# A change to a kernel

A Trainium2 kernel in Tile for eight cores. Each change is traced through the code before it is run; then its result is given, and at the end why.

## The inputs

From the reference program:

~~~python
kernel_name = 'mk_conv_seq_d1_conv_nchw512_3e84c6'
def setup_float32(seed: int = 0):
    np.random.seed(seed)
    _w = jnp.asarray
    def _rec_inputs():
        import jax
        import jax.numpy as jnp
        _gk = jax.random.key(0)
        x = -0.0001732 + 1 * jax.random.normal(jax.random.fold_in(_gk, 1), (4, 512, 48, 48), jnp.float32)
        return x
    x = _rec_inputs()
    def _L0_conv_setup():
        import math
        import jax, jax.numpy as jnp
        import numpy as np
        EPS = 1e-05
        NUM_GROUPS = 32
        def _group_norm(x, scale, bias):
            b, c, h, w = x.shape
            xr = x.reshape(b, NUM_GROUPS, c // NUM_GROUPS, h, w)
            mean = xr.mean(axis=(2, 3, 4), keepdims=True)
            var = xr.var(axis=(2, 3, 4), keepdims=True)
            xn = ((xr - mean) * jax.lax.rsqrt(var + EPS)).reshape(b, c, h, w)
            return xn * scale[None, :, None, None] + bias[None, :, None, None]
        key = jax.random.key(0)
        ks = jax.random.split(key, 4)
        B, C, H, W = (4, 512, 48, 48)
        return {'x': jax.random.normal(ks[0], (B, C, H, W), dtype=jnp.float32), 'gn_scale': jnp.ones((C,), dtype=jnp.float32), 'gn_bias': jnp.zeros((C,), dtype=jnp.float32), 'qkv_w': jax.random.normal(ks[1], (3 * C, C), dtype=jnp.float32) * (1.0 / math.sqrt(C)), 'qkv_b': jnp.zeros((3 * C,), dtype=jnp.float32), 'proj_w': jax.random.normal(ks[2], (C, C), dtype=jnp.float32) * (1.0 / math.sqrt(C)), 'proj_b': jnp.zeros((C,), dtype=jnp.float32), 'num_heads': 8}
    _L0_conv_all = _L0_conv_setup()
    _L0_conv_in = {k: v for k, v in _L0_conv_all.items() if k in ('gn_scale', 'gn_bias', 'qkv_w', 'qkv_b', 'proj_w', 'proj_b', )}
    del _L0_conv_all
    return {
        "x": x,
        "L0_conv_gn_scale": _L0_conv_in["gn_scale"],
        "L0_conv_gn_bias": _L0_conv_in["gn_bias"],
        "L0_conv_qkv_w": _L0_conv_in["qkv_w"],
        "L0_conv_qkv_b": _L0_conv_in["qkv_b"],
        "L0_conv_proj_w": _L0_conv_in["proj_w"],
        "L0_conv_proj_b": _L0_conv_in["proj_b"],
    }
def setup_inputs():
    return {k: jnp.asarray(v).astype(jnp.bfloat16) for k, v in setup_float32(0).items()}
~~~

## The kernel

This version passes the check below.

~~~python
import numpy as np
from concourse import mybir
import concourse.bass as bass
from concourse.libnrt import PhysicalAddress, get_dma_mask_from_physical, logical_to_physical_core_id
from concourse.masks import make_identity
BF = mybir.dt.bfloat16
F16 = mybir.dt.float16
F32 = mybir.dt.float32
I32 = mybir.dt.int32
I16 = mybir.dt.int16
ACT = mybir.ActivationFunctionType
ALU = mybir.AluOpType
ET = mybir.EngineType
AX = mybir.AxisListType
T = 1152
NT = T // 128
CHUNKS = [(0, 256), (256, 256), (512, 256), (768, 256), (1024, 128)]
VW = 65
KV = T + NT * 2 * VW
SCALE = float(np.float16(1.0 / np.sqrt(np.sqrt(64.0)))) ** 2
GROUP = [list(range(8))]
def input_shard_spec():
    return {"x": (("core_a", "core_b"), None, "hbm", None)}
def _phys(arm, rank):
    lg = arm.logical - arm.logical % 8 + rank
    return logical_to_physical_core_id(lg, arm.node_id_4 & 1, trn_type="TRN2")
def _route(arm, rank, engines=16):
    me, to = arm.pa.phys, _phys(arm, rank)
    free = get_dma_mask_from_physical(me, to)
    mine = [e for e in range(16) if free >> e & 1][:engines]
    pa = PhysicalAddress.from_phys(to)
    return dict(pid=pa.pnc, routing_id=pa.rid, dma_engine_mask=sum(1 << e for e in mine)), len(mine)
def kernel(tc, ins, outs):
    nc = tc.nc
    x_in = ins["x"][0].rearrange("(ct p) h w -> p ct (h w)", p=128)
    gsc, gbi = ins["L0_conv_gn_scale"], ins["L0_conv_gn_bias"]
    qkv_w, qkv_b = ins["L0_conv_qkv_w"], ins["L0_conv_qkv_b"]
    proj_w, proj_b = ins["L0_conv_proj_w"], ins["L0_conv_proj_b"]
    out = outs[0]
    import contextlib
    with contextlib.ExitStack() as es:
        P = lambda name, bufs: es.enter_context(tc.sbuf_pool(name=name, bufs=bufs))
        cst = P("cst", 1)
        wpool = P("wnat", 3)
        ppool = P("pexp", 13)
        npool = P("norm", 2)
        spool = P("small", 1)
        apool = P("aT", 3)
        S_ps = es.enter_context(tc.psum_pool(name="S", bufs=2))
        F_ps = es.enter_context(tc.psum_pool(name="F", bufs=1))
        A_ps = es.enter_context(tc.psum_pool(name="A", bufs=1))
        x_sb = cst.tile([128, 4, T], BF, name="x_sb")
        xn = cst.tile([128, 4, T], BF, name="xn")
        wT = [cst.tile([128, 4, 384], BF, name=f"wT{h}") for h in range(4)]
        pT = cst.tile([128, 4, 512], BF, name="pT")
        q_sb = [cst.tile([128, T], F16, name=f"q{h}") for h in range(4)]
        kv_own = [cst.tile([128, KV], F16, name=f"kvo{h}") for h in range(4)]
        kv_par = [cst.tile([128, KV], F16, name=f"kvp{h}") for h in range(4)]
        SENDS = [(4, w) for _, w in CHUNKS[:4]] + [(2, CHUNKS[4][1])] * 2
        recv = [cst.tile([128, 7, n * w], BF, name=f"recv{g}") for g, (n, w) in enumerate(SENDS)]
        stat = cst.tile([128, 8], F32, name="stat")
        stat_par = cst.tile([128, 8], F32, name="stat_par")
        ident = cst.tile([128, 128], BF, name="ident")
        G = cst.tile([128, 128], F32, name="G")
        vecs = cst.tile([128, 32], F32, name="vecs")
        vb = cst.tile([128, 512], BF, name="vb")
        rows = cst.tile([20, 128], BF, name="rows")
        colf = cst.tile([128, 20], F32, name="colf")
        ok_i = cst.tile([1, 1], I32, name="ok_i")
        ok_m = cst.tile([128, 1], I16, name="ok_m")
        cc = es.enter_context(tc.collective(
            replica_groups=GROUP, sems=11,
            shared_outs=[stat_par[:]] + [t[:] for t in kv_par] + [t[:] for t in recv]))
        sems = cc.sems
        w_view = qkv_w.rearrange("(s h p) c -> p h s c", s=3, h=4, p=128)
        pw_view = proj_w.rearrange("(o p) c -> p o c", p=128)
        for ct in range(4):
            nc.sync.dma_start(out=x_sb[:, ct, :], in_=x_in[:, ct, :])
        wn = [None] * 4
        def load_w(h):
            wn[h] = wpool.tile([128, 3, 512], BF, name=f"wn{h}", tag="wn")
            if h > 1:
                nc.gpsimd.tensor_copy(wn[h][:, 0, 0:1], stat_par[:, 0:1])
            nc.sync.dma_start(out=wn[h][:], in_=w_view[:, h])
        load_w(0)
        nc.sync.dma_start(out=rows[0:4, :], in_=gsc.rearrange("(c p) -> c p", p=128))
        nc.sync.dma_start(out=rows[4:8, :], in_=gbi.rearrange("(c p) -> c p", p=128))
        nc.sync.dma_start(out=rows[8:16, :], in_=qkv_b[0:1024].rearrange("(c p) -> c p", p=128))
        nc.sync.dma_start(out=rows[16:20, :], in_=proj_b.rearrange("(c p) -> c p", p=128))
        nc.sync.dma_start(out=vb[:], in_=qkv_b[1024:1536].rearrange("(o c) -> o c", o=1).broadcast_to([128, 512]))
        load_w(1)
        pwn = wpool.tile([128, 4, 512], BF, name="pwn", tag="pwn", bufs=1)
        ones_r = spool.tile([1, 128], F32, name="ones_r")
        nc.vector.memset(ones_r[:], 1.0)
        halves = spool.tile([128, 2], BF, name="halves")
        nc.vector.memset(halves[:], 0.0)
        nc.vector.memset(halves[0:64, 0:1], 1.0)
        nc.vector.memset(halves[64:128, 1:2], 1.0)
        one = spool.tile([128, 1], F32, name="one")
        nc.vector.memset(one[:], 1.0)
        seen = spool.tile([128, 2, 1], F32, name="seen")
        warm = spool.tile([128, 1], F32, name="warm")
        nc.scalar.activation(out=warm[:], in_=one[:], func=ACT.Sqrt)
        make_identity(nc, ident[:])
        nc.gpsimd.memset(G[:], 1.0 / 32.0)
        Gv = G[:].rearrange("p (g c) -> p g c", c=16)
        nc.gpsimd.affine_select(out=Gv, in_=Gv, compare_op=ALU.is_ge, fill=0.0, base=0,
                                pattern=[[-16, 8], [0, 16]], channel_multiplier=1)
        nc.gpsimd.affine_select(out=Gv, in_=Gv, compare_op=ALU.is_ge, fill=0.0, base=15,
                                pattern=[[16, 8], [0, 16]], channel_multiplier=-1)
        for h in range(4):
            ones = kv_own[h][:, T:].rearrange("p (j d) -> p j d", d=VW)[:, :, 64:65]
            nc.gpsimd.memset(ones, 1.0)
        bn = spool.tile([128, 4, 3, 6], F32, name="bn")
        junk = spool.tile([128, T], BF, name="junk")
        acc = spool.tile([128, 2], F32, name="acc")
        sq = spool.tile([128, 4], F32, name="sq")
        st = stat[:].rearrange("p (c k) -> p c k", k=2)
        nc.scalar.activation(out=junk[:], in_=x_sb[:, 1, :], func=ACT.Identity, accum_out=acc[:, 0:1])
        nc.scalar.activation(out=junk[:], in_=x_sb[:, 1, :], func=ACT.Square, accum_out=acc[:, 1:2])
        for ct in (0, 2, 3):
            for c in range(3):
                nc.vector.bn_stats(out=bn[:, ct, c, :], in_=x_sb[:, ct, c * 384:(c + 1) * 384])
            nc.vector.bn_aggr(out=st[:, ct, :], in_=bn[:, ct])
            nc.vector.scalar_tensor_tensor(out=st[:, ct, 1:2], in0=st[:, ct, 0:1], scalar=st[:, ct, 0:1],
                                           in1=st[:, ct, 1:2], op0=ALU.mult, op1=ALU.add)
        nc.gpsimd.tensor_scalar(out=st[:, 1, :], in0=acc[:], scalar1=1.0 / T, scalar2=0.0, op0=ALU.mult, op1=ALU.add)
        def send_pair(dst, src, sem):
            for arm in tc.SwitchCoreId([ET.Pool], n=128):
                r, n = _route(arm, arm.logical % 8 ^ 1)
                assert n == 16
                cc.remote_dma(dst, src, remote_sem=sem, **r)
            cc.wait_inc(sem, 16, acquire=[dst])
        send_pair(stat_par[:], stat[:], sems[0])
        load_w(2)
        load_w(3)
        nc.gpsimd.tensor_copy(pwn[:, 0, 0:1], stat_par[:, 0:1])
        nc.sync.dma_start(out=pwn[:], in_=pw_view)
        def bank_pair(dt=F32, n=512):
            return [F_ps.tile([128, n], dt, name=f"F{b}", tag=f"F{b}")[:] for b in range(2)]
        def s_pair(dt=F32, n=512):
            t = S_ps.tile([128, 2, n], dt, name="S", tag="S")
            return [t[:, b, :] for b in range(2)]
        def normalize(ct, lo, n, eng):
            o, i_ = xn[:, ct, lo:lo + n], x_sb[:, ct, lo:lo + n]
            if eng is nc.scalar:
                nc.scalar.activation(out=o, in_=i_, func=ACT.Identity, scale=ga[:, ct:ct + 1], bias=gb[:, ct:ct + 1])
            else:
                eng.tensor_scalar(out=o, in0=i_, scalar1=ga[:, ct:ct + 1], scalar2=gb[:, ct:ct + 1],
                                  op0=ALU.mult, op1=ALU.add)
        with tc.manual_schedule(engines={ET.PE, ET.Activation}):
            TR = 66.0
            def w_fill(h, copies, pair=bank_pair):
                st = {}
                def tr(k):
                    if k == 0:
                        st["ps"] = pair(BF, 1024)
                    for ct in range(4):
                        o = k % 2 * 512 + ct * 128
                        nc.tensor.transpose(st["ps"][k // 2][:, o:o + 128], wn[h][:, k, ct * 128:(ct + 1) * 128], ident[:])
                    if k == 2:
                        for i, copy in enumerate(copies):
                            copy(wT[h][:, :, i * 128:(i + 1) * 128],
                                 st["ps"][i // 2][:, i % 2 * 512:i % 2 * 512 + 512].rearrange("p (c o) -> p c o", c=4))
                return [(4 * TR + 200, lambda k=k: tr(k)) for k in range(3)]
            def p_fill():
                st = {}
                def tr(ct):
                    if ct == 0:
                        st["ps"] = bank_pair(BF, 1024)
                    for o in range(4):
                        nc.tensor.transpose(st["ps"][ct // 2][:, (ct % 2 * 4 + o) * 128:(ct % 2 * 4 + o + 1) * 128],
                                            pwn[:, o, ct * 128:(ct + 1) * 128], ident[:])
                    if ct % 2:
                        nc.vector.tensor_copy(pT[:, ct - 1:ct + 1, :].rearrange("p c o -> p (c o)"), st["ps"][ct // 2])
                return [(4 * TR + 200, lambda ct=ct: tr(ct)) for ct in range(4)]
            def run(fill):
                for _, fn in fill:
                    fn()
            cps = s_pair(BF, 1024)[0]
            nc.tensor.transpose(cps[:, 0:20], rows[:], ident[0:20, 0:20])
            nc.scalar.copy(colf[:], cps[:, 0:20])
            gam, bet, bqk, pbf = colf[:, 0:4], colf[:, 4:8], colf[:, 8:16], colf[:, 16:20]
            late = []
            run(w_fill(0, [nc.scalar.copy] * 2 + [lambda *a: late.append(a)], s_pair))
            def warm_up(n):
                for _ in range(n):
                    nc.tensor.matmul(wps[0][:, 0:256], lhsT=ident[:], rhs=x_sb[:, 0, 0:256], start=True, stop=True)
            wps = bank_pair()
            warm_up(2)
            gps = A_ps.tile([128, 512], F32, name="av0")
            nc.tensor.matmul(gps[:, 0:8], lhsT=G[:], rhs=stat[:], start=True, stop=False)
            warm_up(1)
            nc.tensor.matmul(gps[:, 0:8], lhsT=G[:], rhs=stat_par[:], start=False, stop=True)
            warm_up(12)
            sm4 = lambda name: spool.tile([128, 4], F32, name=name)
            gm = gps[:, 0:8].rearrange("p (c k) -> p c k", k=2)
            msq, var, sd, rs, ga, mg, nb, gb = map(sm4, ["msq", "var", "sd", "rs", "ga", "mg", "nb", "gb"])
            nc.scalar.activation(out=msq[:], in_=gm[:, :, 0], func=ACT.Square)
            nc.vector.tensor_tensor(out=var[:], in0=gm[:, :, 1], in1=msq[:], op=ALU.subtract)
            nc.vector.tensor_scalar(out=var[:], in0=var[:], scalar1=0.0, scalar2=1e-5, op0=ALU.max, op1=ALU.add)
            nc.scalar.activation(out=sd[:], in_=var[:], func=ACT.Sqrt)
            nc.scalar.activation(out=warm[:], in_=sd[:, 0:1], func=ACT.Exp, scale=-1.0)
            nc.vector.tensor_tensor(out=mg[:], in0=gm[:, :, 0], in1=gam, op=ALU.mult)
            nc.vector.reciprocal(out=rs[:], in_=sd[:])
            nc.vector.tensor_tensor(out=ga[:], in0=rs[:], in1=gam, op=ALU.mult)
            nc.vector.tensor_tensor(out=nb[:], in0=rs[:], in1=mg[:], op=ALU.mult)
            nc.vector.tensor_tensor(out=gb[:], in0=bet, in1=nb[:], op=ALU.subtract)
            for ct in range(4):
                normalize(ct, 0, 256, nc.scalar if ct == 3 else nc.vector)
            for ct in range(4):
                normalize(ct, 512, 640, nc.gpsimd)
            for ct in range(2):
                normalize(ct, 256, 256, nc.vector)
            ROWS = [slice(0, 64), slice(64, 128)]
            paused = set()
            def order(ps):
                with tc.high_priority():
                    nc.vector.tensor_copy(seen[:, 0, :], ps[0][:, 0:1])
                    nc.vector.tensor_copy(seen[:, 1, :], ps[1][:, 0:1])
            def proj_fill(jobs, full=False, act="", pair=bank_pair):
                st = {}
                ops = []
                for flip in range(1 if full else 2):
                    for ct in range(4):
                        for i in range(max(map(len, jobs))):
                            ops.append((ct, flip, i))
                def mm(ct, flip, i):
                    for r in range(2):
                        b = r ^ flip
                        if i >= len(jobs[b]):
                            continue
                        rw, (kind, h, a, n) = slice(0, 128) if full else ROWS[r], jobs[b][i]
                        o = sum(j[3] for j in jobs[b][:i])
                        dst = st["ps"][b][:, o:o + n]
                        if kind == "v":
                            e0 = 256 + (a % 128)
                            lhsT, rhs = xn[rw, ct, a // 128 * 128:a // 128 * 128 + 128], wT[h][rw, ct, e0:e0 + n]
                        else:
                            s0 = 0 if kind == "q" else 128
                            lhsT, rhs = wT[h][rw, ct, s0:s0 + 128], xn[rw, ct, a:a + n]
                        nc.tensor.matmul(dst, lhsT=lhsT, rhs=rhs, start=(ct == 0 and flip == 0 and i == 0),
                                         stop=(ct == 3 and (full or flip == 1)), skip_group_check=True)
                def drain(eng):
                    for b in range(2):
                        o = i = 0
                        while i < len(jobs[b]):
                            kind, h, a, n = jobs[b][i]
                            if kind == "v":
                                m = 1
                                while n == 128 and i + m < len(jobs[b]) and jobs[b][i + m][0] == "v":
                                    m += 1
                                j0, e0, ne = a // 128, a % 128 // 64, n // 64
                                dst = kv_own[h][:, T:].rearrange("p (j e d) -> p j e d", e=2, d=VW)
                                bias = vb[:, h * 128 + a % 128:h * 128 + a % 128 + n]
                                bias = bias.rearrange("p (o e d) -> p o e d", o=1, d=64).broadcast_to([128, m, ne, 64])
                                nc.vector.tensor_tensor(
                                    out=dst[:, j0:j0 + m, e0:e0 + ne, 0:64],
                                    in0=st["ps"][b][:, o:o + m * n].rearrange("p (j e d) -> p j e d", j=m, d=64),
                                    in1=bias, op=ALU.add)
                            else:
                                m = 1
                                si = 0 if kind == "q" else 1
                                dst, src = (q_sb, kv_own)[si][h][:, a:a + n], st["ps"][b][:, o:o + n]
                                bias = bqk[:, si * 4 + h:si * 4 + h + 1]
                                if kind in eng:
                                    nc.scalar.activation(out=dst, in_=src, func=ACT.Identity, bias=bias)
                                else:
                                    nc.vector.tensor_scalar(out=dst, in0=src, scalar1=bias, scalar2=None, op0=ALU.add)
                            o += m * n
                            i += m
                def step(k):
                    if k == 0:
                        st["ps"] = pair()
                    mm(*ops[k])
                    if not full and 2 * (k + 1) == len(ops):
                        order(st["ps"])
                    if k + 1 == len(ops):
                        drain(act)
                def cost(op):
                    ns = [sum(e[3] for e in j) for j in jobs]
                    return 0.0 if op[2] else (sum(ns) if full else max(ns)) * 0.52
                fns = [(cost(ops[k]), lambda k=k: step(k)) for k in range(len(ops))]
                if not full:
                    paused.add(fns[len(ops) // 2 - 1][1])
                return fns
            q = lambda h, a, n: [("q", h, a, n)]
            k_ = lambda h, a, n: [("k", h, a, n)]
            v = lambda h, *js: [("v", h, j * 128, 128) for j in js]
            def send_kv(h):
                send_pair(kv_par[h][:], kv_own[h][:], sems[1 + h])
            units = [(0, c) for c in range(4)] + [(h, c) for h in range(1, 4) for c in range(3)]
            units += [(h, 3) for h in range(1, 4)] + [(h, 4) for h in range(4)]
            unit = {hc: u for u, hc in enumerate(units)}
            P_t, S_t, AV, aT, an_t = {}, {}, {}, {}, {}
            def steps_of(u):
                w = CHUNKS[units[u][1]][1]
                n = 512 // w
                return [(u, list(range(j, min(j + n, 18)))) for j in range(0, 18, n)]
            def kt(h, j):
                t = kv_own[h] if j < NT else kv_par[h]
                return t[:, j % NT * 128:(j % NT + 1) * 128]
            def vt(h, j):
                t = kv_own[h] if j < NT else kv_par[h]
                return t[:, T:].rearrange("p (j e d) -> p j e d", e=2, d=VW)[:, j % NT]
            def QK(st_):
                u, js = st_
                h, c = units[u]
                lo, w = CHUNKS[c]
                s_t = S_t[u, js[0]] = S_ps.tile([128, 2, 512], F32, name="S", tag="S")
                for i, j in enumerate(js):
                    k = kt(h, j)
                    for e, rw in enumerate(ROWS):
                        nc.tensor.matmul(s_t[:, e, i * w:(i + 1) * w], lhsT=k[rw], rhs=q_sb[h][rw, lo:lo + w],
                                         start=True, stop=True, skip_group_check=True)
            def EXP(st_):
                u, js = st_
                n = len(js) * CHUNKS[units[u][1]][1]
                p = P_t[u, js[0]] = ppool.tile([128, 2, 512], BF, name="P")
                nc.scalar.activation(out=p[:, :, 0:n], in_=S_t.pop((u, js[0]))[:, :, 0:n], func=ACT.Exp, scale=SCALE)
            def AVM(st_):
                u, js = st_
                h, c = units[u]
                w = CHUNKS[c][1]
                nt = w // 128
                if js[0] == 0:
                    AV[u] = [A_ps.tile([128, 512], F32, name=f"av{r}") for r in range(2)]
                p = P_t.pop((u, js[0]))
                for i, j in enumerate(js):
                    v = vt(h, j)
                    for e in range(2):
                        for t in range(nt):
                            n = e * nt + t
                            o = i * w + t * 128
                            for r, rw in enumerate(ROWS):
                                nc.tensor.matmul(AV[u][r][:, n * VW:(n + 1) * VW], lhsT=p[rw, e, o:o + 128],
                                                 rhs=v[rw, e, :], start=(j == 0 and n == 0), stop=(j == 17),
                                                 skip_group_check=True)
                if js[-1] == 17:
                    with tc.high_priority():
                        norm(u)
            def norm(u):
                nt = CHUNKS[units[u][1]][1] // 128
                n = 2 * nt
                a0, a1 = AV.pop(u)
                tmp = npool.tile([128, 4 * VW], F32, name="tmp")
                nc.vector.tensor_copy(tmp[:, 0:n * VW], a1[:, 0:n * VW])
                sm = npool.tile([128, 4, VW], F32, name="sm")
                nc.vector.tensor_tensor(out=sm[:, 0:n].rearrange("p n d -> p (n d)"), in0=a0[:, 0:n * VW],
                                        in1=tmp[:, 0:n * VW], op=ALU.add)
                rec = npool.tile([128, 4, 1], F32, name="rec")
                nc.vector.reciprocal(out=rec[:, 0:n], in_=sm[:, 0:n, 64:65])
                an = an_t[u] = npool.tile([128, 2, 2, 64], BF, name="an", bufs=4)
                nc.vector.tensor_tensor(out=an[:, 0:nt].rearrange("p t e d -> p e t d"),
                                        in0=sm[:, 0:n, 0:64].rearrange("p (e t) d -> p e t d", e=2),
                                        in1=rec[:, 0:n].rearrange("p (e t) o -> p e t o", e=2).broadcast_to([128, 2, nt, 64]),
                                        op=ALU.mult)
            def a_fill(hcs, s=False):
                def go():
                    safe = state.get("safe")
                    ps = s_pair(BF, 1024)[0] if s else F_ps.tile([128, 1024], BF, name="F0", tag="F0")[:]
                    o = 0
                    for h, c in hcs:
                        w = CHUNKS[c][1]
                        if c not in aT:
                            aT[c] = apool.tile([128, 4, w], BF, name=f"aT{c}", bufs=1)
                        an = an_t.pop(unit[h, c])
                        for t in range(w // 128):
                            nc.tensor.transpose(ps[:, o + t * 128:o + (t + 1) * 128],
                                                an[:, t].rearrange("p e d -> p (e d)"), ident[:])
                        o += w
                    o = 0
                    for h, c in hcs:
                        w = CHUNKS[c][1]
                        if safe:
                            nc.vector.copy_predicated(out=aT[c][:, h, 0:w], mask=ok_m[:].broadcast_to([128, w]),
                                                      data=ps[:, o:o + w])
                        else:
                            nc.vector.tensor_copy(aT[c][:, h, 0:w], ps[:, o:o + w])
                        o += w
                return [(200 + TR * sum(CHUNKS[c][1] // 128 for _, c in hcs), go)]
            LIMIT = 60.0
            groups = [wn[1 + i // 4][:].rearrange("p s c -> p (s c)")[:, i % 4 * 384:i % 4 * 384 + 384] for i in range(12)]
            sources = [kv[h][:, 0:T] for h in range(4) for kv in (kv_own, kv_par)] + [q_sb[h][:] for h in range(4)]
            def group_sum(i, part=0):
                lo, n = [(0, T), (0, 768), (768, 384)][part]
                o, n = lo // 3, n // 3
                a, b, c = [junk[:, k * n:(k + 1) * n] for k in range(3)]
                add = lambda o, a, b: nc.gpsimd.tensor_tensor(out=o, in0=a, in1=b, op=ALU.add)
                src = sources[i][:, lo:lo + 3 * n]
                nc.gpsimd.tensor_tensor(out=junk[:, 0:3 * n], in0=src, in1=src, op=ALU.mult)
                add(a, a, b)
                add(groups[i][:, o:o + n], a, c)
            def flag_fill():
                st = {}
                def mm(k):
                    if k == 0:
                        st["ps"] = F_ps.tile([128, 512], F32, name="F1", tag="F1")
                    for i in range(18 * k, 18 * k + 18):
                        nc.tensor.matmul(st["ps"][:, 2 * i:2 * i + 2], lhsT=groups[i // 3][:, i % 3 * 128:i % 3 * 128 + 128],
                                         rhs=halves[:], start=True, stop=True, skip_group_check=True)
                    if k == 1:
                        mx = spool.tile([128, 2], F32, name="mx")
                        st["mb"] = spool.tile([128, 2], BF, name="mb")
                        nc.vector.tensor_reduce(out=mx[:, 0:1], in_=st["ps"][:, 0:48], op=ALU.max, axis=AX.X)
                        nc.vector.tensor_reduce(out=mx[:, 1:2], in_=st["ps"][:, 48:72], op=ALU.max, axis=AX.X)
                        nc.vector.tensor_scalar(out=st["mb"][:], in0=mx[:], scalar1=1e30, scalar2=None, op0=ALU.min)
                def go2():
                    mb = st["mb"]
                    ps = F_ps.tile([128, 512], F32, name="F0", tag="F0")
                    for k in range(2):
                        nc.tensor.matmul(ps[0:1, k * 128:k * 128 + 128], lhsT=mb[:, k:k + 1], rhs=ident[:],
                                         start=True, stop=True, skip_group_check=True)
                    top = spool.tile([1, 2], F32, name="top2")
                    okf = st["okf"] = spool.tile([1, 1], F32, name="okf")
                    nc.vector.tensor_reduce(out=top[:], in_=ps[0:1, 0:256].rearrange("p (k t) -> p k t", k=2),
                                            op=ALU.max, axis=AX.X)
                    nc.vector.tensor_scalar(out=top[:, 0:1], in0=top[:, 0:1], scalar1=1e-3, scalar2=None, op0=ALU.max)
                    nc.vector.tensor_scalar(out=okf[:], in0=top[:, 1:2], scalar1=top[:, 0:1], scalar2=(LIMIT / SCALE) ** 2,
                                            op0=ALU.mult, op1=ALU.is_le)
                    nc.vector.tensor_copy(ok_i[:], okf[:])
                def go3():
                    ps = F_ps.tile([128, 512], F32, name="F1", tag="F1")
                    nc.tensor.matmul(ps[:, 0:1], lhsT=ones_r[:], rhs=st["okf"][:], start=True, stop=True)
                    nc.vector.tensor_copy(ok_m[:], ps[:, 0:1])
                return [(18 * 40.0, lambda k=k: mm(k)) for k in range(2)], [(300, go2)], [(200, go3)]
            def slow_softmax(c):
                lo, w = CHUNKS[c]
                pieces = [(kv, a, min(512, T - a)) for kv in (kv_own, kv_par) for a in range(0, T, 512)]
                flat = [wn[i][:].rearrange("p s c -> p (s c)") for i in range(1, 4)]
                def row(transposed, j):
                    if j < 12:
                        return flat[2 * transposed][:, j * 128:j * 128 + 128]
                    j += 6 * transposed - 12
                    return flat[1][:, j * 128:j * 128 + 128]
                for h in range(4):
                    for t in range(w // 128):
                        q0 = lo + t * 128
                        an = npool.tile([128, 2, 64], BF, name="an_s")
                        for e, rw in enumerate(ROWS):
                            def scores(i):
                                kv, a, n = pieces[i]
                                ps = F_ps.tile([128, 512], F32, name=f"F{i % 2}", tag=f"F{i % 2}")
                                nc.tensor.matmul(ps[:, 0:n], lhsT=q_sb[h][rw, q0:q0 + 128], rhs=kv[h][rw, a:a + n],
                                                 start=True, stop=True)
                                return ps[:, 0:n]
                            top = npool.tile([128, 8], F32, name="top")
                            for i in range(6):
                                nc.vector.tensor_reduce(out=top[:, i:i + 1], in_=scores(i), op=ALU.max, axis=AX.X)
                            nc.vector.tensor_reduce(out=top[:, 6:7], in_=top[:, 0:6], op=ALU.max, axis=AX.X)
                            nc.vector.tensor_scalar(out=top[:, 7:8], in0=top[:, 6:7], scalar1=-SCALE, scalar2=None,
                                                    op0=ALU.mult)
                            for i in range(6):
                                sc = scores(i)
                                kv, a, n = pieces[i]
                                for j in range(n // 128):
                                    g = (i // 3) * NT + a // 128 + j
                                    nc.scalar.activation(out=row(0, g), in_=sc[:, j * 128:j * 128 + 128], func=ACT.Exp,
                                                         scale=SCALE, bias=top[:, 7:8])
                            for b in range(3):
                                ps = F_ps.tile([128, 1024], BF, name="F0", tag="F0")
                                for j in range(6):
                                    nc.tensor.transpose(ps[:, j * 128:j * 128 + 128], row(0, 6 * b + j), ident[:])
                                to = flat[2][:, b * 768:b * 768 + 768] if b < 2 else flat[1][:, 768:1536]
                                nc.vector.tensor_copy(to, ps[:, 0:768])
                            ps = F_ps.tile([128, 512], F32, name="F1", tag="F1")
                            for j in range(18):
                                nc.tensor.matmul(ps[:, 0:VW], lhsT=row(1, j), rhs=vt(h, j)[:, e, :],
                                                 start=j == 0, stop=j == 17)
                            nc.vector.reciprocal(out=top[:, 0:1], in_=ps[:, 64:65])
                            nc.vector.tensor_scalar(out=an[:, e, :], in0=ps[:, 0:64], scalar1=top[:, 0:1], scalar2=None,
                                                    op0=ALU.mult)
                        ps = F_ps.tile([128, 1024], BF, name="F0", tag="F0")
                        nc.tensor.transpose(ps[:, 0:128], an[:].rearrange("p e d -> p (e d)"), ident[:])
                        nc.vector.tensor_copy(aT[c][:, h, t * 128:t * 128 + 128], ps[:, 0:128])
            def y_of(c, lo_oc, n):
                lo, w = CHUNKS[c]
                o = 4 * lo + lo_oc * w
                return xn[:].rearrange("p c t -> p (c t)")[:, o:o + n * w]
            GUARDS = [ET.PE, ET.Activation, ET.DVE]
            def guard():
                for c in range(5):
                    if c not in aT:
                        aT[c] = apool.tile([128, 4, CHUNKS[c][1]], BF, name=f"aT{c}", bufs=1)
                ok = nc.values_load(ok_i[:], engines=GUARDS, skip_runtime_bounds_check_because="only compared with zero")
                with tc.If(ok == 0):
                    for c in range(5):
                        slow_softmax(c)
                state["safe"] = True
            lst = {}
            def last_fill(hs):
                c = len(CHUNKS) - 1
                lo, w = CHUNKS[c]
                def go():
                    if 0 in hs:
                        lst["ps"] = bank_pair()
                        for oc in range(4):
                            nc.tensor.matmul(lst["ps"][oc % 2][:, oc // 2 * w:(oc // 2 + 1) * w], lhsT=ident[:],
                                             rhs=x_sb[:, oc, lo:lo + w], start=oc < 2, stop=False, skip_group_check=True)
                    for oc in range(4):
                        for h in hs:
                            nc.tensor.matmul(lst["ps"][oc % 2][:, oc // 2 * w:(oc // 2 + 1) * w],
                                             lhsT=pT[:, h, oc * 128:(oc + 1) * 128], rhs=aT[c][:, h, 0:w],
                                             start=False, stop=h == 3, skip_group_check=True)
                    if 3 in hs:
                        for oc in range(4):
                            o, i = y_of(c, oc, 1), lst["ps"][oc % 2][:, oc // 2 * w:(oc // 2 + 1) * w]
                            if oc % 2:
                                nc.scalar.activation(out=o, in_=i, func=ACT.Identity, bias=pbf[:, oc:oc + 1])
                            else:
                                nc.vector.tensor_scalar(out=o, in0=i, scalar1=pbf[:, oc:oc + 1], scalar2=None, op0=ALU.add)
                return [(200 + (4 * len(hs) + (4 if 0 in hs else 0)) * TR, go)]
            def o_fill(c, ocs, full=False):
                lo, w = CHUNKS[c]
                st = {}
                ops = [(h, flip, i) for flip in range(1 if full else 2) for h in range(4) for i in range(len(ocs) // 2)]
                def step(k):
                    h, flip, i = ops[k]
                    if k == 0:
                        st["ps"] = bank_pair()
                    for r in range(2):
                        b, rw = r ^ flip, slice(0, 128) if full else ROWS[r]
                        oc = ocs[2 * i + b]
                        nc.tensor.matmul(st["ps"][b][:, i * w:(i + 1) * w], lhsT=pT[rw, h, oc * 128:(oc + 1) * 128],
                                         rhs=aT[c][rw, h, 0:w], start=(h == 0 and flip == 0 and i == 0),
                                         stop=(h == 3 and (full or flip == 1)), skip_group_check=True)
                    if not full and 2 * (k + 1) == len(ops):
                        order(st["ps"])
                    if k + 1 == len(ops):
                        for i in range(len(ocs)):
                            nc.vector.scalar_tensor_tensor(
                                out=y_of(c, ocs[i], 1), in0=st["ps"][i % 2][:, i // 2 * w:(i // 2 + 1) * w],
                                scalar=pbf[:, ocs[i]:ocs[i] + 1], in1=x_sb[:, ocs[i], lo:lo + w],
                                op0=ALU.add, op1=ALU.add)
                fns = [(w * 0.52, lambda k=k: step(k)) for k in range(len(ops))]
                paused.add(fns[len(ops) // 2 - 1][1])
                return fns
            def gather(g):
                c, ocs = (g, range(4)) if g < 4 else (4, range(2 * g - 8, 2 * g - 6))
                lo, w = CHUNKS[c]
                sem = sems[5 + g]
                y = y_of(c, ocs[0], len(ocs))
                for arm in tc.SwitchCoreId([ET.Pool, ET.SP], n=512):
                    rank = arm.logical % 8
                    if rank == 0:
                        total = 0
                        for r in range(1, 8):
                            total += bin(get_dma_mask_from_physical(_phys(arm, r), arm.pa.phys)).count("1")
                        cc.wait_inc(sem, total, acquire=[recv[g][:]])
                        for r in range(8):
                            o = out[r // 2].rearrange("(oc p) h w -> p oc (h w)", p=128)
                            o = o[:, ocs[0]:ocs[-1] + 1, r % 2 * T + lo: r % 2 * T + lo + w]
                            src = (y if r == 0 else recv[g][:, r - 1, :]).rearrange("p (oc w) -> p oc w", w=w)
                            nc.sync.dma_start(out=o, in_=src)
                    else:
                        rt, n = _route(arm, 0)
                        cc.remote_dma(recv[g][:, rank - 1, :], y, remote_sem=sem, **rt)
            OWN = 3
            allsteps = [steps_of(u) for u in range(len(units))]
            seq = [allsteps[u][i] for i in range(4) for u in range(OWN)]
            for u in range(OWN):
                seq += allsteps[u][4:]
            for u in range(OWN, len(units)):
                seq += allsteps[u]
            avseq = [s_ for u in range(len(units)) for s_ in allsteps[u]]
            pos = {(s_[0], s_[1][0]): i for i, s_ in enumerate(seq)}
            n = len(seq)
            last = {u: max(i for i, s_ in enumerate(seq) if s_[0] == u) for u in range(len(units))}
            end = {units[u]: last[u] for u in last}
            queue = []
            def at(step, pieces):
                queue.append((step, pieces))
            call = lambda fn, *a: [(0, lambda: fn(*a))]
            def a_pair():
                return [A_ps.tile([128, 512], F32, name=f"av{b}")[:] for b in range(2)]
            at(0, proj_fill([k_(0, 512, 256), k_(0, 768, 256)], True, pair=a_pair))
            at(0, proj_fill([v(0, 0, 1, 2, 3), v(0, 4, 5, 6, 7)], True))
            at(0, proj_fill([k_(0, 1024, 128), v(0, 8)], True, pair=a_pair))
            at(0, call(send_kv, 0))
            at(0, proj_fill([q(0, 768, 256), []], True))
            at(end[0, 3] + 4, a_fill([(0, c) for c in range(4)]))
            for h in range(1, 3):
                at(end[h, 2] + 4, a_fill([(h, c) for c in range(3)]))
            for h in range(1, 4):
                at(0, w_fill(h, [nc.vector.tensor_copy] * 3))
                at(0, proj_fill([q(h, 0, 512), k_(h, 0, 512)]))
                at(0, proj_fill([v(h, 0, 1, 2, 3), v(h, 4, 5, 6, 7)]))
                at(0, proj_fill([k_(h, 512, 512), q(h, 512, 256) + k_(h, 1024, 128) + v(h, 8)]))
                at(0, call(send_kv, h))
                for i in (2 * h - 2, 2 * h - 1):
                    at(0, call(group_sum, i))
            for i in range(8, 12):
                at(0, call(group_sum, i, 1))
            for i in (6, 7):
                at(0, call(group_sum, i))
            at(0, proj_fill([q(0, 1024, 128) + q(1, 768, 384), q(2, 768, 384)]))
            for i in range(8, 11):
                at(0, call(group_sum, i, 2))
            at(0, proj_fill([q(3, 768, 256), q(3, 1024, 128)], True))
            at(0, call(group_sum, 11, 2))
            at(0, p_fill())
            for fill in flag_fill():
                at(0, fill)
            at(0, call(guard))
            for c in range(3):
                t = end[3, c] + 4
                at(t, a_fill([(3, c)]))
                at(t, o_fill(c, [0, 1]))
                at(t, o_fill(c, [2, 3]))
                at(t, call(gather, c))
            at(end[2, 3] + 4, a_fill([(1, 3), (2, 3)]))
            t = end[3, 3] + 3
            at(t, a_fill([(3, 3)]))
            at(t, o_fill(3, [0, 1]))
            at(t, o_fill(3, [2, 3]))
            at(t, call(gather, 3))
            at(end[1, 4] + 4, a_fill([(0, 4), (1, 4)]))
            at(end[2, 4] + 3, a_fill([(2, 4)]))
            at(end[2, 4] + 3, last_fill(range(3)))
            state = {"ops": [], "t": 0, "credit": 0.0}
            def pump(g, budget):
                state["credit"] = min(state["credit"], 350.0) + budget
                while True:
                    if not state["ops"]:
                        nxt = next((e for e in queue if e[0] <= g), None)
                        if nxt is None or (sum(c for c, _ in nxt[1]) and g < state["t"]):
                            return
                        queue.remove(nxt)
                        state["ops"] = list(nxt[1])
                    cost, fn = state["ops"][0]
                    if cost and state["credit"] <= 0:
                        return
                    state["busy"] = state.get("busy", 0) + cost
                    fn()
                    state["credit"] -= cost
                    state["ops"].pop(0)
                    if fn in paused:
                        paused.discard(fn)
                        return
                    if not state["ops"]:
                        busy = state.pop("busy")
                        if busy:
                            state["t"] = g + (0 if g <= 6 else 2 if busy <= 300 else 3)
            run(proj_fill([q(0, 0, 256), k_(0, 0, 256)], True, act="q"))
            nc.scalar.copy(*late[0])
            for ct in range(2, 4):
                normalize(ct, 256, 256, nc.vector)
            run(proj_fill([q(0, 256, 256), k_(0, 256, 256)], True, pair=s_pair))
            QK(seq[0])
            run(proj_fill([q(0, 512, 256), []], True))
            QK(seq[1])
            ai = hold = 0
            for g in range(n):
                EXP(seq[g])
                if g + 2 < n:
                    QK(seq[g + 2])
                budget = 1060.0 if g < 4 else 650.0
                for _ in range(2 if g > 4 else 0):
                    if ai < n and g >= hold and pos[avseq[ai][0], avseq[ai][1][0]] <= g - 1:
                        AVM(avseq[ai])
                        if avseq[ai][1][-1] == 17:
                            hold = g + 2
                        ai += 1
                        budget -= 264.0
                pump(g, budget)
            while ai < n:
                AVM(avseq[ai])
                ai += 1
            g = n + 10
            while queue or state["ops"]:
                pump(g, 10.0 ** 6)
                g += 10
            run(a_fill([(3, 4)], True))
            run(last_fill([3]))
            gather(4)
            gather(5)
~~~

## The check

Each version is built for the chip and then run in the instruction-level simulator with its race detector on. The run must end, and the outputs must be finite and agree with the reference within bounds. A version can fail by a data race, a semaphore race, a deadlock, NaN or inf, wrong values, a read of memory that it has not written, or a refusal by the build. The simulator fills memory that was never written with NaN and refuses most reads of bytes that still belong to an earlier tile. Tile gives a tile its slot at its first write; tiles of one tag take their slots in the order in which the code first writes them, while other ready work may be reordered; a deadlock over slots is found when the kernel is built.

## Change 1, to the kernel above

~~~diff
--- before.py
+++ after.py
@@ -573,6 +573,10 @@
             call = lambda fn, *a: [(0, lambda: fn(*a))]
             def a_pair():
                 return [A_ps.tile([128, 512], F32, name=f"av{b}")[:] for b in range(2)]
+            for step, sums in ((28, ((0, 0), (1, 0))), (40, ((2, 0), (3, 0))),
+                               (60, ((4, 0), (5, 0), (8, 1), (9, 1), (10, 1)))):
+                for i, part in sums:
+                    at(step, call(group_sum, i, part))
             at(0, proj_fill([k_(0, 512, 256), k_(0, 768, 256)], True, pair=a_pair))
             at(0, proj_fill([v(0, 0, 1, 2, 3), v(0, 4, 5, 6, 7)], True))
             at(0, proj_fill([k_(0, 1024, 128), v(0, 8)], True, pair=a_pair))
@@ -587,12 +591,8 @@
                 at(0, proj_fill([v(h, 0, 1, 2, 3), v(h, 4, 5, 6, 7)]))
                 at(0, proj_fill([k_(h, 512, 512), q(h, 512, 256) + k_(h, 1024, 128) + v(h, 8)]))
                 at(0, call(send_kv, h))
-                for i in (2 * h - 2, 2 * h - 1):
-                    at(0, call(group_sum, i))
-            for i in range(8, 12):
-                at(0, call(group_sum, i, 1))
-            for i in (6, 7):
-                at(0, call(group_sum, i))
+            for i, part in ((6, 0), (11, 1), (7, 0)):
+                at(0, call(group_sum, i, part))
             at(0, proj_fill([q(0, 1024, 128) + q(1, 768, 384), q(2, 768, 384)]))
             for i in range(8, 11):
                 at(0, call(group_sum, i, 2))
@@ -600,7 +600,7 @@
             at(0, call(group_sum, 11, 2))
             at(0, p_fill())
             for fill in flag_fill():
-                at(0, fill)
+                at(100, fill)
             at(0, call(guard))
             for c in range(3):
                 t = end[3, c] + 4
~~~

### Trace

1. Hunks in order.
 - Hunk 1 puts nine zero-cost `group_sum` calls at the front of `queue`, gated at steps 28 (sums 0, 1), 40 (2, 3) and 60 (4, 5, and part 1 of 8, 9, 10). They read `kv_own`, `kv_par` and `q_sb`, use `junk`, and write `groups`, which are views of `wn[1..3]`.
 - Hunk 2 removes the old sums after each head and keeps (6,0), (11,1), (7,0) after head 3.
 - Hunk 3 changes `flag_fill` from `at(0, fill)` to `at(100, fill)`. It touches F0, F1, `mx`, `mb`, `okf`, `ok_i` and `ok_m`. `guard` stays at step 0. No shape, semaphore or pool changes.

2. How the queue chooses. `nxt = next((e for e in queue if e[0] <= g), None)` takes the first eligible entry and skips ineligible ones. `sum(c for c, _ in nxt[1]) and g < state["t"]` delays only entries with cost. List position alone therefore no longer orders entries whose gates differ, and every moved item needs its trace step worked out.

3. Budgets. 16 units of 9 steps plus 4 units of 5 give n = 164. The budget is 1060 for g < 4, then 650 less 264 per AVM. With `pos <= g - 1` and `hold = g + 2`: g=5 gives 122, g=6 650, g=7 386, g=8 and 9 650, g=10 386, g=11 and 12 650, g=13 to 17 386, g=18 650, g=19 to 22 122, g=23 386, g=24 650, g=25 to 28 122, g=29 386, g=30 650, g=31 to 33 122, g=34 to 36 386, g=37 650. From g=38 the nine-step pattern is one 122, seven 386, one 650. Carried credit is capped at 350.

4. First trips, by hand. The k(0) fill costs 4×266 and ends at g=0. The v fill (4×532) ends at g=2. The k/v rest, `send_kv(0)` and q(0,768) end at g=3. `w_fill(1)` (3×464) runs at g=4 to 6. The q/k fill of head 1 ends at g=10, giving t=13. The v fill ends at 16 (t=19). The third fill ends at 24 (t=27), and `send_kv(1)` follows at once. `w_fill(2)` runs at g=27, 29 and 30.

5. Do sums 0 and 1 overwrite `wn[1]` before its transposes? At g=28 `w_fill(2)` is mid-flight with credit below zero, so the sums are traced at g=30. `w_fill(1)` was traced by g=6, and sources `kv_own[0]`, `kv_par[0]` were written or sent at g=0 to 3. The destination `groups[0..1]` lies in `wn[1]`, whose last transpose precedes it in trace order; Tile tracks that write-after-read.

6. Sums 2 and 3. The q/k fill of head 2 runs g=33 to 37 (t=40). At g=40 the front entries run first. `kv_own[1]` is complete since g=24 and `kv_par[1]` since `send_pair`'s `acquire=[dst]`. `groups[2..3]` are still in `wn[1]`. Clean.

7. Sums 4, 5 and the q parts touch `wn[2]` and `wn[3]`. The `a_fill` gated at 39 runs at g=40 (728, t=43). Head 2's v fill runs g=43 to 46, and its third fill g=49 to 52 with `send_kv(2)` at 52. `w_fill(3)` runs wholly at g=55 on credit 1000: 536, 72, −392 (t=58). Head 3's q/k fill runs g=58 to 62, so the step-60 entries are traced at g=62. All three `wn[3]` transposes precede them, `kv_own[2]` and `kv_par[2]` exist, and columns 0:768 of `q_sb[0..2]` were written by the q(h,0,512) and q(h,512,256) jobs (for head 0 the opening q fills). `group_sum` part 1 reads 0:768 only.

8. Head 3. The v fill runs g=65 to 69 (t=72), the `a_fill` gated at 66 runs at g=72 (t=75), and the third fill runs g=75 to 78. `send_kv(3)` and sums 6, 11 part 1 and 7 follow at g=78; their sources were just traced. All twelve groups receive part 0, or parts 1 and 2, once: 0 to 7 whole, 8 to 11 split at 768. The sums' `junk` use stays among GpSimd instructions of one tile, which Tile orders by semaphore where needed.

9. The tail of the ungated list. The q(0,1024)+q(1)/q(2) fill runs g=81 to 84 (t=87), then sums 8 to 10 part 2 at once. The q(3) fill is 4×199.7 against credit 736 at g=87, ending at −63 (t=90), then sum 11 part 2. `p_fill` is 4×464: at g=90 credit 736 goes to 272, then −192; at g=91 458 goes to −6; at g=92 116 goes to −348. It ends at g=92.

10. What does the queue pick at g=92, inside the same `while True`? The remaining entries in order are: the head-2 `a_fill` gated at 93, three flag pieces gated at 100, then `at(0, call(guard))`. 93 and 100 exceed 92. `guard` is eligible, and its cost is 0, so t=95 does not hold it. `guard` is traced at g=92, at least eight steps before any part of `flag_fill`.

11. Does anything else write `ok_i` earlier? It is allocated as `cst.tile([1, 1], I32, name="ok_i")`, and its only write is `nc.vector.tensor_copy(ok_i[:], okf[:])` in `go2`, now traced at g ≥ 100. No memset exists. `nc.values_load(ok_i[:], engines=GUARDS, ...)` thus precedes the only write in program order, so Tile has no producer for it to wait on. PE, Activation and DVE load never-written bytes into registers and branch on them with `tc.If(ok == 0)`.

12. Could the estimate slip past 100? `p_fill` would have to end five steps later; the budgets from g=84 to 92 leave no such drift, and the added sums cost 0.

13. Consequence for `ok_m`. `guard` sets `state["safe"] = True`, so an `a_fill` chosen afterwards, such as the one gated at 93 (traced by about g=95 to 99 once credit allows), uses `copy_predicated` with `mask=ok_m[:]`. `ok_m` is written only in `go3`, after g=100. That is a second unwritten read. If the branch were taken, `slow_softmax` would also overwrite `wn[1..3]`, holding the sums.

14. Weighing. The moved sums are sound. The gate on `flag_fill` lets the ungated `guard` overtake it on every schedule, since this is trace order and not engine timing. The forecast is a read of `ok_i` before its first write, met ahead of any wrong value; a refusal or deadlock at build from a tile read without a writer is the lesser alternative.

Verdict before the run: it reads memory that it has not written, or goes out of bounds (chance of passing: 4 in 100).

### Result

The version read memory that it had not written, or went out of bounds.

~~~text
concourse.bass_interp.WorkerFailure: Worker process crashed during simulation: 1 (exit code 1), 2 (exit code 1), 3 (exit code 1), 4 (exit code 1), 5 (exit code 1), 6 (exit code 1), 7 (exit code 1), 8 (exit code 1)
Worker 1 raised RuntimeError: Attempt to read data for sbuf tensor ok_i_154 (id: 38) accessed memory that's uninitialized
(The other workers' errors are in this exception's `raised`, and on stderr.)
~~~

## Trying a fix

Steps 10 and 11 found it: the read of `ok_i_154` that worker 1 refuses is the `values_load` in `guard`, still gated at 0 while `flag_fill` waits for 100. The repair must keep `guard` behind all flag pieces and ahead of the `o_fill` calls.

~~~diff
--- before.py
+++ after.py
@@ -602,5 +602,5 @@
             for fill in flag_fill():
                 at(100, fill)
-            at(0, call(guard))
+            at(100, call(guard))
             for c in range(3):
                 t = end[3, c] + 4
~~~

With equal gates, list order puts `guard` after all three flag pieces, so `ok_i` and `ok_m` are written first. The first `o_fill` is gated at 102 and stands later in the list. The `a_fill` gated at 93 now copies plainly before `guard`. The remaining risk is the later tail: `an` has four slots, and by count at most three stay pending. The moved sums have their sources, so a second fault looks unlikely. Chance of passing: 90 in 100.

The patched version passed the check.

The run confirms that the equal gate cures the fault; the patched version was not run on a chip. All three hunks of the change stay. What is given up is the trace of `guard` at g=92: by the budgets the last flag piece and then `guard` come at g=105, before the `a_fill` at 107. The pass shows no slot deadlock, but it does not measure the forecast's count of pending `an` tiles.

## Why change 1 failed

The rule is in `next((e for e in queue if e[0] <= g), None)`: list order ranks only entries whose gates are open, and zero cost passes `state["t"]` and the credit. Before the change, gate 0 on both kept `guard` behind the flag pieces.

On a chip (not run) harm is likely: the branch would follow leftover bytes, and head 2's results would be copied under an unwritten mask.

The trace in hindsight. The forecast was right, by the real cause. Step 10 decided it, and the budgets of step 3 and the pump steps to g=92 hold when recounted.

Step 5 is loose about when `kv_own[0]` was written: it is sent at g=3, but K columns 0:512 are drained before the loop by the two opening `k_(0, 0, 256)` and `k_(0, 256, 256)` fills. Step 3 is false in giving its nine-step pattern no end: from g=146 the units of five steps have a five-step pattern. Nothing depends on either.

The result settles step 14's lesser alternative: the build gave a program. Step 13's `ok_m` read follows from the code but was not reached in the failing run. The patched version lacks it, since `go3` precedes `guard` there and the `a_fill` gated at 93, traced at g=95, still uses `tensor_copy`. The moved sums are unchanged in the patched version, which passes.

To carry over. When a change raises the gate of an entry in a queue that skips ineligible entries, check every later entry that reads its results, or overwrites what it uses, and keeps a lower gate, zero-cost ones above all: list order no longer protects them.
